# A change to a kernel

A Trainium2 kernel in raw Bass. Each change is traced through the code before it is run; then its result is given, and at the end why.

## The inputs

The reference program's inputs, by name, type and shape:

~~~text
L0_attn_x: float32 [32, 256, 128]
L0_attn_qn_w: float32 [128]
L0_attn_qn_b: float32 [128]
L0_attn_q_w: float32 [128, 128]
L0_attn_q_b: float32 [128]
L0_attn_kvn_w: float32 [128]
L0_attn_kvn_b: float32 [128]
L0_attn_kv_w: float32 [128, 256]
L0_attn_kv_b: float32 [256]
L0_attn_out_w: float32 [128, 128]
L0_attn_out_b: float32 [128]
L0_attn_ln_w: float32 [8]
L0_attn_ln_b: float32 [8]
L0_attn_rh_w: float32 [128, 1]
L0_attn_rh_b: float32 [1]
L0_ffn_routing_token: float32 [128]
L0_ffn_gamma_light: float32 [128]
L0_ffn_w1_light: float32 [128, 64]
L0_ffn_b1_light: float32 [64]
L0_ffn_w2_light: float32 [64, 128]
L0_ffn_b2_light: float32 [128]
L0_ffn_gamma_heavy: float32 [128]
L0_ffn_w1_heavy: float32 [128, 512]
L0_ffn_b1_heavy: float32 [512]
L0_ffn_w2_heavy: float32 [512, 128]
L0_ffn_b2_heavy: float32 [128]
L1_attn_W_qkv: float32 [384, 128]
L1_attn_b_qkv: float32 [384]
L1_ffn_norm_scale: float32 [128]
L1_ffn_gate_w: float32 [32, 128]
L1_ffn_gate_b: float32 [32]
L1_ffn_w1: float32 [32, 256, 128]
L1_ffn_b1: float32 [32, 256]
L1_ffn_w2: float32 [32, 128, 128]
L1_ffn_b2: float32 [32, 128]
~~~

## The kernel

This version passes the check below. Parts that the changes do not touch are left out, as marked.

~~~python
import numpy as np
import concourse.bass as bass
from concourse import mybir
from contextlib import ExitStack
F32 = mybir.dt.float32
BF16 = mybir.dt.bfloat16
I32 = mybir.dt.int32
U32 = mybir.dt.uint32
ALU = mybir.AluOpType
ACT = mybir.ActivationFunctionType
AXX = mybir.AxisListType.X
P = 128
# ... lines 13 to 97 left out
def ffn_stage(nc, core, tag, dram, clear_slots):
# ... lines 99 to 110 left out
    with ExitStack() as ctx:
# ... lines 112 to 136 left out
        cut = sb("route_cut", [NB, SEQ])
# ... lines 138 to 218 left out
        def _(pool):
# ... lines 220 to 222 left out
            pool.sem_inc(hls_used, 2)
# ... lines 224 to 233 left out
        def _(act):
            act.sem_inc(hl_ready, 2)
# ... lines 236 to 271 left out
        def _(dve):
# ... lines 273 to 391 left out
            dve.sem_inc(new_used, 1)
            dve.sem_inc(stats_used, 1)
# ... lines 394 to 416 left out
                last = pe.transpose(bank[4][0:NB, a * P:(a + 1) * P], fac_v[:, :, a], core.ident[:, :])
            last.then_inc(fac_psum, 1)
            pe.wait_ge(slots_ready, 1)
            for n, r in enumerate((slotrow, selrow)):
                for a in range(2):
                    last = pe.transpose(bank[5][:, (2 * n + a) * NB:(2 * n + a + 1) * NB], r[:, a * P:(a + 1) * P],
                                        core.ident[0:NB, 0:NB])
            last.then_inc(slots_psum, 1)
            with pe.Fori(0, NG // 2) as j:
                for u in range(2):
                    g = 2 * j + u
                    pe.wait_ge(pick_ready, g + 1)
                    for half in range(2):
                        pe.wait_ge(xr_ready, 2 * g + NQ + half + 1)
                        for t in range(QT):
                            b, a = 2 * half + t // 2, t % 2
                            last = pe.matmul(bank[0][:, b * P:(b + 1) * P], xr[:, half, t, :],
                                             pick[:, u, 2 * b + a, :], start=(a == 0), stop=(a == 1))
                        last.then_inc(xg_psum, 1)
                    for t in range(GT):
                        last = pe.transpose(bank[1 + t // 4][:, t % 4 * P:(t % 4 + 1) * P], pickw[:, u, t, :],
                                            core.ident[:, :])
                    last.then_inc(pickT_psum, 1)
                    pe.wait_ge(hls_ready, g + 1)
                    for t in range(GT):
                        last = pe.matmul(bank[6 + t // 4][:, t % 4 * P:(t % 4 + 1) * P],
                                         hls[:, u, t * P:(t + 1) * P], w2l[:, :], start=(t % 4 == 0), stop=False,
                                         skip_group_check=True)
                    last.then_inc(hls_used, 1)
                    pe.wait_ge(xg_ready, g + 1)
                    for c in range(HC):
                        if c >= 2:
                            pe.wait_ge(hh_ready, g * HC + c - 1)
                        pe.matmul(bank[4 + c % 2][:, :], w1h[:, c * P:(c + 1) * P], xg[:, :], start=True, stop=True
                                  ).then_inc(hh_psum, 1)
                    pe.wait_ge(hh_ready, g * HC + HC)
                    for b in range(GB):
                        for c in range(HC):
                            last = pe.matmul(bank[3][:, b * P:(b + 1) * P], hh[:, c, b * P:(b + 1) * P],
                                             w2h[:, c, :], start=(c == 0), stop=(c == HC - 1))
                    last.then_inc(y_psum, 1)
                    pe.wait_ge(pickT_ready, 2 * g + 2)
                    pe.wait_ge(y_ready, g + 1)
                    for t in range(GT):
                        last = pe.matmul(bank[6 + t // 4][:, t % 4 * P:(t % 4 + 1) * P], pickT[:, t, :],
                                         y[:, t // 2, :], start=False, stop=True, skip_group_check=True)
                    last.then_inc(out_psum, 1)
def attention_stage(nc, core, tag, dram):
    H, DH = 16, 8
    BT = SEQ // P
    NINE, PARTS = 9, 3
    KR = NINE * DH + PARTS
# ... lines 469 to 475 stand in the diff
    HEAD_EPS = 1e-5
    with ExitStack() as ctx:
        sb = lambda name, shape, dtype=F32: core.sb(f"{tag}_{name}", shape, dtype, ctx)
        sem = lambda name: core.sem(f"{tag}_{name}", ctx)
        bank = core.psum
        B_X, B_PROJ, B_Z, B_MAX, B_ATT, B_PV = 0, 1, 2, (3, 4), (5, 6), 7
        w = sb("w_in", [P, QKR + D])
        w_out = sb("w_out", [P, D])
        norm_w, norm_b = sb("norm_w", [P, 2]), sb("norm_b", [P, 2])
        head_w, head_b = sb("head_w", [P, 1]), sb("head_b", [P, 1])
        rh_b = sb("rh_b", [P, 1])
        bias_in = sb("bias_in_row", [1, QKR + 2 * D])
        brest = sb("bias_rest", [1, QKR + 2 * D])
        bpart = sb("bias_parts", [1, PARTS, QKR + 2 * D], BF16)
        bias = sb("bias_rows", [PARTS, QKR + 2 * D], BF16)
        ones3 = sb("ones3", [PARTS, P], BF16)
        cos, sin = sb("cos", [P, BT, DH]), sb("sin", [P, BT, DH])
        r12, nm12, sfac = sb("ln_ln_scale", [P, NT]), sb("ln_ln_shift", [P, NT]), sb("radius_factor", [P, NT])
        tmp, tmp2 = sb("tmp", [P, NT]), sb("tmp2", [P, NT])
        xn = sb("x_norm", [P, BT, D])
        xT = sb("x_norm_T", [P, BT * P])
        proj = sb("projected", [P, 2, BT, QKR + D])
        by_cos, by_sin = sb("by_cos", [P, BT, 2 * D]), sb("by_sin", [P, BT, 2 * D])
        y = sb("qk_rotated", [P, BT, 2 * D])
        centred, square = sb("centred", [P, BT, 2 * D]), by_cos
        total, total2 = sb("head_total", [P, BT, 2 * H]), sb("head_square_total", [P, BT, 2 * H])
        spread, rstd = sb("head_variance", [P, BT, 2 * H]), sb("head_rstd", [P, BT, 2 * H])
        newton = sb("newton", [P, BT, 2 * H])
        radius, eps_r = sb("radius", [P, BT]), sb("eps_over_radius2", [P, BT])
        z = sb("qk_normed", [P, BT, 2, D])
        zT, zrest = sb("qk_T", [P, 2 * SEQ]), sb("qk_T_rest", [P, 2 * SEQ])
        zpart = sb("qk_parts", [P, 2, PARTS, SEQ], BF16)
        stack_q = [sb(f"q_stack{u}", [KR, H * SEQ], BF16) for u in range(2)]
        stack_k = [sb(f"k_stack{u}", [KR, H * SEQ], BF16) for u in range(2)]
        HH = H // 2
        maxima = sb("maxima", [P, BT, H])
        mpart, mrest = sb("maxima_parts", [HH, 2, PARTS, SEQ], BF16), sb("maxima_rest", [HH, SEQ])
        v1 = sb("v_and_one", [P, 2, BT, H, VC])
        probs = sb("exps", [P, RING, CH * SEQ])
        oT = sb("attended_T", [P, QUAD, SEQ])
        inv = sb("inv_total", [P, BT, H])
        att = sb("attended", [P, BT, D])
        attT = sb("attended_all_T", [P, BT * P])
        bn_raw, bn_new = sb("bn_raw", [P, BT, 6]), sb("bn_new", [P, BT, 2])
        fence, pool_fence, fence_ready = sb("fence", [P, 1]), sb("pool_fence", [P, 2]), sem("fence_ready")
        parts_dram = nc.dram_tensor(f"{tag}_parts", (2, 2, PARTS * P, SEQ), BF16).ap()
        w_loaded, bias_ready, bias_moved, set_up = sem("w_loaded"), sem("bias_ready"), sem("bias_moved"), sem("set_up")
        sqrt_ready, bias_psum, dve_start = sem("sqrt_ready"), sem("bias_psum"), sem("dve_start")
        xn_ready, xT_psum, xT_ready = sem("xn_ready"), sem("xT_psum"), sem("xT_ready")
        proj_psum, proj_ready = sem("proj_psum"), sem("proj_ready")
        cos_done, sin_ready, rope_ready = sem("cos_done"), sem("sin_ready"), sem("rope_ready")
        total_ready, centred_ready, square_ready = sem("total_ready"), sem("centred_ready"), sem("square_ready")
# ... lines 528 to 559 left out
        def _(sp):
# ... lines 561 to 577 left out
            def step(i, u, attend, finish, maxima_, prepare):
# ... lines 579 to 587 left out
                needs = ((parts_stored[1 - u], of_parity(i + 1, 1 - u, 2)), (att_psum, NC * i)) if maxima_ else None
                if attend:
                    maxima_rows(i, u, 1, needs)
                elif maxima_:
                    for s, n in needs:
                        wait(sp, s, n)
                if maxima_:
# ... lines 595 to 607 left out
                if prepare:
# ... lines 609 to 619 left out
        def _(pool):
# ... lines 621 to 623 left out
            def step(i, u, attend, finish, maxima_, prepare):
                if maxima_:
                    wait(pool, pv_done, NC // CH * i)
# ... lines 627 to 632 left out
                if prepare:
# ... lines 634 to 646 left out
        def _(pe):
# ... lines 648 to 654 left out
            def attend_chunk(i, u, c):
                quad, kt, pair = c // 4, c // 2 % 2, c % 2
                wait(pe, exp_ready, NC * i + c - 1)
# ... lines 658 to 663 left out
            def maxima_chunk(i, u, c):
                pair, qt = c // 2, c % 2
                wait(pe, max_ready, NC * (i + 1) + c - 1)
# ... lines 667 to 673 left out
            def pv(i, u, n):
                quad, kt = n // 2, n % 2
                wait(pe, exp_ready, NC * i + 2 * n + 2)
# ... lines 677 to 713 left out
                for quad in range(QUAD):
                    last = pe.transpose(bank[B_Z][:, quad * P:(quad + 1) * P], oT[:, quad, t * P:(t + 1) * P],
                                        core.ident[:, :])
                last.then_inc(o_psum, 1)
            def attended_to_T(b):
                wait(pe, att_ready, BT * (b + 1))
                wait(pe, xT_ready, min(b + 4, NB) if isinstance(b, int) else b + 4)
                for t in range(BT):
                    last = pe.transpose(bank[B_X][:, t * P:(t + 1) * P], att[:, t, :], core.ident[:, :])
                last.then_inc(attT_psum, 1)
            def output(b):
                wait(pe, attT_ready, b + 1)
                wait(pe, proj_ready, BT * (min(b + 4, NB) if isinstance(b, int) else b + 4))
                for t in range(BT):
                    out = bank[B_PROJ][:, t * P:(t + 1) * P]
                    pe.matmul(out, attT[:, t * P:(t + 1) * P], w_out[:, :], start=True, stop=False)
                    last = pe.matmul(out, ones3[:, :], bias[:, QKR + D:], start=False, stop=True)
                last.then_inc(out_psum, 1)
            def maxima_to_T(b, half):
                wait(pe, max_ready, NC * b + NC // 2 * (half + 1))
                if half == 0:
                    wait(pe, attT_ready, b - 1)
                else:
                    wait(pe, mrest_ready, 2 * b + 1)
                for t in range(BT):
                    last = pe.transpose(bank[B_X][0:HH, t * P:(t + 1) * P], maxima[:, t, half * HH:(half + 1) * HH],
                                        core.ident[:, :])
                last.then_inc(max_psum, 1)
            def step(i, u, attend, finish, maxima_, prepare):
                if attend:
                    maxima_to_T(i, 1)
                    wait(pe, v_ready, i + 1)
                for c in range(NC + LAG):
                    if attend and c % (NC // 2) == 0 and c < NC:
                        wait(pe, max_moved[u][c * 2 // NC], of_parity(i, u, PARTS))
                    if attend and c < NC:
                        attend_chunk(i, u, c)
                    if attend and c >= 3 and c % 2 and c // 2 - 1 < NC // 2:
                        pv(i, u, c // 2 - 1)
                    if maxima_ and c >= LAG:
                        if c == LAG:
                            wait(pe, stacked[1 - u], of_parity(i + 1, 1 - u, STACK_DMAS))
                        maxima_chunk(i, 1 - u, c - LAG)
                    if finish and c in (0, 2):
                        o_to_tokens(i - 1, c // 2)
                    if prepare and c == 0:
                        x_to_T(i + 2)
                    if prepare and c in (2, 4):
                        project(i + 2, c // 2 - 1)
                    if finish and c == 4:
                        attended_to_T(i - 1)
                    if finish and c == 6:
# ... lines 766 to 772 stand in the diff
        def _(act):
            act.wait_ge(dve_start, 1)
            act.activation(tmp2[:, :], tmp[:, :], ACT.Sqrt).then_inc(sqrt_ready, 1)
            act.wait_ge(dve_start, 5)
            act.activation(sfac[:, :], tmp[:, :], ACT.Sqrt).then_inc(sqrt_ready, 1)
            act.wait_ge(set_up, 1)
            act.preload_act_table_set("natural_log_exp_and_others")
            def exps(i, u, c):
                wait(act, att_psum, NC * i + c + 1)
                wait(act, pv_done, NC // 2 * i + (c - RING) // 2 + 1)
                act.activation(probs[:, c % RING, :], bank[B_ATT[c % 2]], ACT.Exp, scale=float(1.0 / np.sqrt(DH))
                               ).then_inc(exp_ready, 1)
            def projected(b, u, t):
                wait(act, proj_psum, BT * b + t + 1)
                wait(act, v_ready, b - 1)
                act.activation(proj[:, u, t, :], bank[B_PROJ][:, 0:QKR + D], ACT.Copy).then_inc(proj_ready, 1)
            def attended(i, half):
                wait(act, pv_done, NC // 2 * i + NC // 4 * (half + 1))
                wait(act, o_psum, BT * i)
                act.activation(oT[:, 2 * half:2 * half + 2, :], bank[B_PV], ACT.Copy).then_inc(oT_ready, 1)
            def negated1(b, v, half):
                wait(act, max_psum, 2 * b + half + 1)
                wait(act, max_moved[1 - v][half], of_parity(b - 1, 1 - v, PARTS))
                act.activation(mpart[:, half, 0, :], bank[B_X][0:HH, 0:SEQ], ACT.Copy, scale=-1.0
                               ).then_inc(mpart1_ready, 1)
            def negated2(b, half):
                wait(act, mrest_ready, 2 * b + half + 1)
                act.activation(mpart[:, half, 1, :], mrest[:, :], ACT.Copy).then_inc(mpart2_ready, 1)
            def step(i, u, attend, finish, maxima_, prepare):
                b = i + 2
                if attend:
                    negated1(i, u, 1)
                for c in range(NC):
                    if attend:
# ... lines 807 to 816 stand in the diff
                    if prepare and c in (2, 4):
                        projected(b, u, c // 2 - 1)
                    if finish and c == 4:
                        wait(act, attT_psum, i)
                        act.activation(attT[:, :], bank[B_X][:, 0:BT * P], ACT.Copy).then_inc(attT_ready, 1)
                    if prepare and c == 9:
                        wait(act, centred_ready, b + 1)
                        wait(act, rope_ready, b + 1)
                        act.activation(square[:, :, :], centred[:, :, :], ACT.Square).then_inc(square_ready, 1)
                    if prepare and c == 12:
                        wait(act, spread_ready, b + 1)
                        act.activation(newton[:, :, :], spread[:, :, :], ACT.Ln).then_inc(ln_done, 1)
                        wait(act, ln_done, b + 1)
                        act.activation(rstd[:, :, :], newton[:, :, :], ACT.Exp, scale=-0.5).then_inc(rstd_ready, 1)
                    if attend and c == 10:
                        attended(i, 0)
                    if prepare and c == 15:
                        wait(act, z_psum, b + 1)
                        act.activation(zT[:, :], bank[B_Z], ACT.Identity, scale=head_w[:, :], bias=head_b[:, :]
                                       ).then_inc(zT_ready, 1)
                        wait(act, zT_ready, b + 1)
                        wait(act, parts_stored[1 - u], of_parity(b - 1, 1 - u, 2))
                        act.activation(zpart[:, :, 0, :], zT[:, :].rearrange("p (s t) -> p s t", s=2), ACT.Copy
                                       ).then_inc(part1_ready, 1)
                    if prepare and c == 15:
                        wait(act, rest_ready, b + 1)
                        act.activation(zpart[:, :, 1, :], zrest[:, :].rearrange("p (s t) -> p s t", s=2), ACT.Copy
# ... lines 844 to 849 stand in the diff
            var, mean = core.stats[:, :, 1], core.stats[:, :, 0]
            c0 = Chain(dve, dve_start)
            c0.link(dve.tensor_scalar(tmp[:, :], var, LN_EPS, None, ALU.add))
            dve.wait_ge(sqrt_ready, 1)
            c0.link(dve.reciprocal(r12[:, :], tmp2[:, :]))
            c0.link(dve.tensor_tensor(tmp2[:, :], r12[:, :], var, ALU.mult))
            c0.link(dve.tensor_tensor(tmp[:, :], r12[:, :], tmp2[:, :], ALU.mult))
            c0.link(dve.tensor_scalar(tmp[:, :], tmp[:, :], LN_EPS, None, ALU.add))
            dve.wait_ge(sqrt_ready, 2)
            c0.link(dve.reciprocal(tmp[:, :], sfac[:, :]))
            c0.link(dve.tensor_tensor(r12[:, :], r12[:, :], tmp[:, :], ALU.mult))
            c0.link(dve.scalar_tensor_tensor(nm12[:, :], mean, -1.0, r12[:, :], ALU.mult, ALU.mult))
            dve.wait_ge(w_loaded, 16 * W_LOADS)
            c0.link(dve.memset(bias_in[:, 2 * D:QKR], 0.0))
            dve.wait_ge(bias_psum, 1)
            for cols in (slice(0, 2 * D), slice(QKR, QKR + D)):
                last = dve.tensor_tensor(bias_in[:, cols], bias_in[:, cols], bank[0][0:1, cols], ALU.add)
            c0.link(last)
            for part in range(PARTS):
                left = bias_in if part == 0 else brest
                c0.link(dve.tensor_copy(bpart[:, part, :], left[:, :]))
                if part < 2:
                    c0.link(dve.tensor_tensor(brest[:, :], left[:, :], bpart[:, part, :], ALU.subtract))
            dve.sem_inc(bias_ready, 1)
            dve.tensor_scalar(w[:, 0:D], w[:, 0:D], norm_w[:, 0:1], None, ALU.mult)
            for cols in (slice(D, 2 * D), slice(QKR, QKR + D)):
                dve.tensor_scalar(w[:, cols], w[:, cols], norm_w[:, 1:2], None, ALU.mult)
            dve.memset(ones3[:, :], 1.0)
            for u in range(2):
                dve.memset(stack_q[u][:, :], 1.0)
                dve.memset(stack_k[u][:, :], 1.0)
                dve.memset(v1[:, u, :, :, :], 0.0)
            c0.link(dve.memset(fence[:, :], 0.0))
            for u in range(2):
                last = dve.memset(v1[:, u, :, :, DH:DH + 1], 1.0)
            c0.link(last)
            dve.sem_inc(set_up, 1)
            prep, fin = Chain(dve, dve_chain), Chain(dve, dve_end)
            heads = lambda a: a.rearrange("p t (h d) -> p t h d", d=DH)
            flat_heads = lambda a: a[:, :, :].rearrange("p t (h d) -> p (t h) d", d=DH)
            small = lambda a: a[:, :, :].rearrange("p t h -> p (t h)")
            per_head = lambda a: small(a).unsqueeze(2).broadcast_to([P, BT * 2 * H, DH])
            PREP_LINKS, FIN_LINKS = 10, 3
            def scale(b):
                wait(dve, xT_psum, b)
                for t in range(BT):
                    last = dve.tensor_scalar(xn[:, t, :], core.x[:, bass.ds(b * BT + t, 1), :],
                                             r12[:, bass.ds(b * BT + t, 1)], nm12[:, bass.ds(b * BT + t, 1)],
                                             ALU.mult, ALU.add)
                last.then_inc(xn_ready, 1)
            def divide(b, t):
                wait(dve, o_psum, BT * b + t + 1)
                o = bank[B_Z].rearrange("p (h c) -> p h c", c=VC)
# ... lines 903 to 907 left out
            def add_output(b):
                fin.count = b * FIN_LINKS
                wait(dve, out_psum, b + 1)
                xb = core.x[:, bass.ds(b * BT, BT), :]
                dve.tensor_tensor(xb, xb, bank[B_PROJ][:, 0:BT * P].rearrange("p (t d) -> p t d", d=D), ALU.add
                                  ).then_inc(x_ready, 1)
                wait(dve, x_ready, b + 1)
                dve.memset(fence[:, :], 0.0)
                for t in range(BT):
                    last = dve.bn_stats(bn_raw[:, t, :], core.x[:, bass.ds(b * BT + t, 1), :])
                fin.link(last)
                dve.memset(fence[:, :], 0.0)
                for t in range(BT):
                    last = dve.bn_aggr(bn_new[:, t, :], bn_raw[:, t, :])
                fin.link(last)
                fin.link(dve.tensor_scalar(core.stats[:, bass.ds(b * BT, BT), :], bn_new[:, :, :], 0.0, None, ALU.add))
            def rotate(b, u):
                wait(dve, proj_ready, BT * (b + 1))
                wait(dve, rope_ready, b)
                src, dst = heads(proj[:, u, :, 0:2 * D]), heads(by_sin[:, :, :])
                table = lambda a: a.unsqueeze(2).broadcast_to([P, BT, 2 * H, DH // 2])
                dve.tensor_tensor(dst[:, :, :, 0::2], src[:, :, :, 1::2], table(sin[:, :, 0::2]), ALU.mult)
                dve.tensor_tensor(dst[:, :, :, 1::2], src[:, :, :, 0::2], table(sin[:, :, 1::2]), ALU.mult
                                  ).then_inc(sin_ready, 1)
                prep.count = b * PREP_LINKS
                wait(dve, spread_ready, b)
                prep.link(dve.tensor_tensor(radius[:, :], proj[:, u, :, 2 * D], sfac[:, bass.ds(b * BT, BT)], ALU.mult))
                prep.link(dve.tensor_scalar(radius[:, :], radius[:, :], rh_b[:, :], 1.0 / 100.0, ALU.add, ALU.mult))
                prep.link(dve.tensor_scalar(radius[:, :], radius[:, :], 0.5, 2.0, ALU.max, ALU.min))
                prep.link(dve.scalar_tensor_tensor(eps_r[:, :], radius[:, :], 1.0 / HEAD_EPS, radius[:, :], ALU.mult,
                                                   ALU.mult))
                prep.link(dve.reciprocal(eps_r[:, :], eps_r[:, :]))
            def centre(b):
                wait(dve, rope_ready, b + 1)
                wait(dve, centred_ready, b)
                wait(dve, z_ready, b)
                prep.link(dve.tensor_reduce(small(total), flat_heads(y), AXX, ALU.add))
                dve.scalar_tensor_tensor(flat_heads(centred), per_head(total), -1.0 / DH, flat_heads(y), ALU.mult, ALU.add
                                         ).then_inc(centred_ready, 1)
            def variance(b):
                wait(dve, square_ready, b + 1)
                prep.link(dve.tensor_reduce(small(total2), flat_heads(square), AXX, ALU.add))
                for t in range(BT):
                    last = dve.tensor_scalar(spread[:, t, :], total2[:, t, :], 1.0 / DH, eps_r[:, t:t + 1], ALU.mult,
                                             ALU.add)
                last.then_inc(spread_ready, 1)
            def normalise(b):
                wait(dve, rstd_ready, b + 1)
                prep.link(dve.tensor_tensor(newton[:, :, :], spread[:, :, :], rstd[:, :, :], ALU.mult))
                prep.link(dve.scalar_tensor_tensor(newton[:, :, :], newton[:, :, :], -0.5, rstd[:, :, :], ALU.mult,
                                                   ALU.mult))
                prep.link(dve.scalar_tensor_tensor(rstd[:, :, :], newton[:, :, :], 1.5, rstd[:, :, :], ALU.add, ALU.mult))
                wait(dve, z_psum, b)
                for t in range(BT):
                    for side in range(2):
                        cols = slice(side * D, (side + 1) * D)
                        last = dve.tensor_tensor(
                            z[:, t, side, :].rearrange("p (d h) -> p h d", h=H),
                            centred[:, t, cols].rearrange("p (h d) -> p h d", d=DH),
                            rstd[:, t, side * H:(side + 1) * H].unsqueeze(2).broadcast_to([P, H, DH]), ALU.mult)
                last.then_inc(z_ready, 1)
            def maxima_chunk(i, c):
                pair, qt = c // 2, c % 2
                wait(dve, s_psum, NC * (i + 1) + c + 1)
                wait(dve, max_psum, 2 * i + 1 + c * 2 // NC)
                dve.tensor_reduce(maxima[:, qt, CH * pair:CH * (pair + 1)],
                                  bank[B_MAX[c % 2]].rearrange("p (h k) -> p h k", h=CH), AXX, ALU.max
                                  ).then_inc(max_ready, 1)
            two = lambda a: a[:, :].rearrange("p (s t) -> p s t", s=2)
            def negated1(b, half):
                wait(dve, mpart1_ready, 2 * b + half + 1)
                wait(dve, mpart3_ready, 2 * b + half)
                dve.scalar_tensor_tensor(mrest[:, :], bank[B_X][0:HH, 0:SEQ], -1.0, mpart[:, half, 0, :], ALU.mult,
                                         ALU.subtract).then_inc(mrest_ready, 1)
            def negated2(b, half):
                wait(dve, mpart2_ready, 2 * b + half + 1)
                dve.tensor_tensor(mpart[:, half, 2, :], mrest[:, :], mpart[:, half, 1, :], ALU.subtract
                                  ).then_inc(mpart3_ready, 1)
            def step(i, u, attend, finish, maxima_, prepare):
                b = i + 2
                if attend:
                    negated1(i, 1)
                    negated2(i, 1)
# ... lines 991 to 1014 stand in the diff
                if prepare:
                    wait(dve, part2_ready, b + 1)
                    dve.tensor_tensor(zpart[:, :, 2, :], two(zrest), zpart[:, :, 1, :], ALU.subtract
                                      ).then_inc(part3_ready, 1)
                if not isinstance(i, int) or i + 3 < NB:
                    scale(b + 1)
            scale(0)
            run(dve, step)
def moe_stage(nc, core, tag, dram):
    E, TOPK, FF = 32, 4, P
    LIMIT, ALPHA, EPS = 7.0, 1.702, 1e-5
    NQ = 4
    TQ = NT // NQ
    ST = QUARTER_SLOT_TILES
    GS = 4
    NS = NQ * ST // GS
    NTG = NT // GS
    IPG = GS * TOPK
    NE = NT * E
    ROUND = float(2 ** 23)
    with ExitStack() as ctx:
        sb = lambda name, shape, dtype=F32, c=None: core.sb(f"{tag}_{name}", shape, dtype, c or ctx)
        sem = lambda name: core.sem(f"{tag}_{name}", ctx)
        bank, flat = core.psum, core.all_psum
        w1 = sb("w1", [P, E * 2 * FF])
        w2 = sb("w2", [P, E * D])
        gate_w = sb("gate_w", [P, E])
        gate_b = sb("gate_b", [P, GS, E])
        nscale = sb("norm_scale", [P, 1])
        b1 = sb("b1_rows", [3, E * 2 * FF], BF16)
        b2 = sb("b2_rows", [3, E * D], BF16)
        ones3 = sb("ones3", [3, P], BF16)
        xs_all = sb("x_scaled", [P, NT, D])
        pos = sb("pos", [P, NT, TOPK], I32)
        weight = sb("weight", [P, NT, TOPK])
        keep = sb("keep_scale", [P, NT])
        kshift = sb("keep_shift", [P, NT])
        tile_expert = sb("tile_expert", [1, NQ * ST], I32)
        w_loaded, b_loaded = sem("w_loaded"), sem("b_loaded")
        w_ready, b_ready, b_moved = sem("w_ready"), sem("b_ready"), sem("b_moved")
        dve_done, sqrt_ready, scales_ready = sem("dve_done"), sem("sqrt_ready"), sem("scales_ready")
        xr_ready, xr_kept = sem("xr_ready"), sem("xr_kept")
        xT_psum, xT_ready, gate_psum = sem("xT_psum"), sem("xT_ready"), sem("gate_psum")
        logits_used = sem("logits_used")
        top_ready, exp_ready, member_ready = sem("top_ready"), sem("exp_ready"), sem("member_ready")
        rank_psum, route_ready, expert_psum = sem("rank_psum"), sem("route_ready"), sem("expert_psum")
        expert_row, expert_moved = sem("expert_row"), sem("expert_moved")
        B1_COLS, B2_COLS = E * 2 * FF // P, E * D // P
        with ExitStack() as c2:
            sb2 = lambda name, shape, dtype=F32: sb(name, shape, dtype, c2)
            rs, nm = sb2("rms_scale", [P, NT]), sb2("rms_shift", [P, NT])
            tmp, tmp2, r1 = sb2("tmp", [P, NT]), sb2("tmp2", [P, NT]), sb2("ln_scale", [P, NT])
# ... lines 1067 to 1161 left out
            def _(dve):
# ... lines 1163 to 1187 left out
                dve.sem_inc(b_ready, 1)
# ... lines 1189 to 1197 left out
                dve.sem_inc(logits_used, 2)
# ... lines 1199 to 1375 left out
        def _(pe):
            pe.sem_inc(xsT_psum, 2)
# ... lines 1378 to 1439 left out
        def _(act):
            act.preload_act_table(ACT.Silu)
            act.sem_inc(y_ready, 2)
# ... lines 1443 to 1481 left out
        def _(dve):
            c = Chain(dve, dve_chain)
            dve.sem_inc(hw_ready, 1)
            dve.sem_inc(lin_ready, 2)
            dve.sem_inc(combined, 2)
# ... lines 1487 to 1542 left out
def retention_stage(nc, core, tag, dram):
# ... lines 1544 to 1546 left out
    BT = SEQ // P
    with ExitStack() as ctx:
# ... lines 1549 to 1576 left out
        sum_psum, prod_done, out_done = sem("sum_psum"), sem("prod_done"), sem("out_done")
# ... lines 1578 to 1580 left out
            sp.dma_start(braw[:, :], dram["b_qkv"].rearrange("(p n) -> p n", p=P)).then_inc(b_loaded, 16)
            sp.dma_start(w[:, :], dram["W_qkv_t"]).then_inc(w_loaded, 16)
            sp.dma_start(upto[:, :], dram["upto"]).then_inc(w_loaded, 16)
            sp.dma_start(cos[:, :, :], dram["cos"]).then_inc(w_loaded, 16)
            sp.dma_start(sin[:, :, :], dram["sin"]).then_inc(w_loaded, 16)
            sp.wait_ge(b_ready, 1)
            for part in range(3):
                sp.dma_start(bias[part:part + 1, :], bpart[:, part, :]).then_inc(b_moved, 16)
            sp.wait_ge(b_moved, 48)
        W_LOADS = 4
        @block.vector
        def _(dve):
            var, mean = core.stats[:, :, 1], core.stats[:, :, 0]
            c = Chain(dve, dve_done)
            c.link(dve.tensor_scalar(tmp[:, :], var, LN_EPS, None, ALU.add))
            dve.wait_ge(sqrt_ready, 1)
            c.link(dve.reciprocal(r1[:, :], tmp2[:, :]))
            c.link(dve.scalar_tensor_tensor(nm[:, :], mean, -1.0, r1[:, :], ALU.mult, ALU.mult))
            dve.memset(ones3[:, :], 1.0)
            dve.memset(ones[:, :], 1.0)
            dve.wait_ge(b_loaded, 16)
            for part in range(3):
                left = braw if part == 0 else brest
                c.link(dve.tensor_copy(bpart[:, part, :], left[:, :]))
                if part < 2:
                    c.link(dve.tensor_tensor(brest[:, :], left[:, :], bpart[:, part, :], ALU.subtract))
            dve.sem_inc(b_ready, 1)
            dve.wait_ge(w_loaded, 16 * W_LOADS)
            c.link(dve.memset(fence[:, :], 0.0))
            before, PER_BATCH = c.count, 6
            def scale(b, u):
                if not (isinstance(b, int) and b < 2):
                    dve.wait_ge(xT_psum, b - 1)
                for t in range(BT):
                    last = dve.tensor_scalar(xn[:, u, t, :], core.x[:, bass.ds(b * BT + t, 1), :],
                                             r1[:, bass.ds(b * BT + t, 1)], nm[:, bass.ds(b * BT + t, 1)],
                                             ALU.mult, ALU.add)
                last.then_inc(xn_ready, 1)
            def rotated_half(b, u):
                dve.wait_ge(qkv_ready, b + 2)
                dve.wait_ge(rope_ready, b + 1)
                heads = lambda a: a.rearrange("p t (h d) -> p t h d", d=DH)
                table = lambda a: a.unsqueeze(2).broadcast_to([P, BT, 2 * H, HALF])
                src, dst = heads(qkv[:, u, :, 0:2 * D]), heads(by_sin[:, :, :])
                dve.tensor_tensor(dst[:, :, :, 0:HALF], src[:, :, :, HALF:], table(sin[:, :, 0:HALF]), ALU.mult)
                dve.tensor_tensor(dst[:, :, :, HALF:], src[:, :, :, 0:HALF], table(sin[:, :, HALF:]), ALU.mult
                                  ).then_inc(sin_ready, 1)
            def finish(b, u):
                c.count = before + b * PER_BATCH
                for t in range(BT):
                    dve.wait_ge(sum_psum, BT * b + t + 1)
                    sums = flat[:, (4 + 2 * t) * 512:(6 + 2 * t) * 512].rearrange("p (h e d) -> p h e d", h=H, e=DH)
                    q = qk[:, u, t, 0:D].rearrange("p (h d) -> p h d", d=DH).unsqueeze(2).broadcast_to([P, H, DH, DH])
# ... lines 1634 to 1640 stand in the diff
                c.link(dve.tensor_tensor(core.x[:, bass.ds(b * BT, BT), :], core.x[:, bass.ds(b * BT, BT), :],
                                         acc[:, :, :], ALU.add))
                dve.memset(fence[:, :], 0.0)
                for t in range(BT):
                    last = dve.bn_stats(bn_raw[:, t, :], core.x[:, bass.ds(b * BT + t, 1), :])
                c.link(last)
                dve.memset(fence[:, :], 0.0)
                for t in range(BT):
                    last = dve.bn_aggr(bn_new[:, t, :], bn_raw[:, t, :])
                c.link(last)
# ... lines 1651 to 1657 stand in the diff
            scale(1, 1)
            rotated_half(0, 0)
            with dve.Fori(0, NB // 2 - 1) as j:
                for u in range(2):
                    rotated_half(2 * j + u + 1, 1 - u)
                    scale(2 * j + u + 2, u)
                    finish(2 * j + u, u)
            rotated_half(NB - 1, 1)
            finish(NB - 2, 0)
            finish(NB - 1, 1)
        @block.gpsimd
        def _(pool):
            pool.wait_ge(set_up, 1)
            pool.wait_ge(w_loaded, 16 * W_LOADS)
            heads = lambda a: a.rearrange("p t (h d) -> p t h d", d=DH)
            with pool.Fori(0, NB // 2) as j:
                for u in range(2):
                    b = 2 * j + u
                    pool.wait_ge(qkv_ready, b + 2)
                    pool.tensor_tensor(heads(by_cos[:, :, :]), heads(qkv[:, u, :, 0:2 * D]),
                                       cos[:, :, :].unsqueeze(2).broadcast_to([P, BT, 2 * H, DH]), ALU.mult
# ... lines 1679 to 1685 stand in the diff
                        k = qk[:, u, t, D:2 * D].rearrange("p (h d) -> p h d", d=DH).unsqueeze(2)
                        v = qkv[:, u, t, 2 * D:].rearrange("p (h e) -> p h e", e=DH).unsqueeze(3)
                        last = pool.tensor_tensor(kv[:, u, t, :].rearrange("p (h e d) -> p h e d", h=H, e=DH),
                                                  k.broadcast_to([P, H, DH, DH]), v.broadcast_to([P, H, DH, DH]),
                                                  ALU.mult)
                    last.then_inc(kv_ready, 1)
        @block.scalar
        def _(act):
            act.wait_ge(dve_done, 1)
            act.activation(tmp2[:, :], tmp[:, :], ACT.Sqrt).then_inc(sqrt_ready, 1)
            act.preload_act_table(ACT.Copy)
            with act.Fori(0, NB // 2) as j:
                for u in range(2):
                    b = 2 * j + u
                    act.wait_ge(xT_psum, b + 1)
                    act.activation(xT[:, u, :], bank[u][:, 0:BT * P], ACT.Copy).then_inc(xT_ready, 1)
                    act.wait_ge(qkv_psum, b + 1)
                    act.wait_ge(kv_ready, b + 1)
                    for t in range(BT):
                        last = act.activation(qkv[:, u, t, :], bank[2 + t][:, 0:3 * D], ACT.Copy)
                    last.then_inc(qkv_ready, 1)
        @block.tensor
        def _(pe):
            pe.wait_ge(b_moved, 48)
            pe.wait_ge(set_up, 1)
            def project(b, u):
                pe.wait_ge(xn_ready, b + 1)
                for t in range(BT):
                    last = pe.transpose(bank[u][:, t * P:(t + 1) * P], xn[:, u, t, :], core.ident[:, :])
                last.then_inc(xT_psum, 1)
                pe.wait_ge(xT_ready, b + 1)
                pe.wait_ge(qkv_ready, b + 1)
                for t in range(BT):
                    pe.matmul(bank[2 + t][:, 0:3 * D], xT[:, u, t * P:(t + 1) * P], w[:, :], start=True, stop=False)
                    last = pe.matmul(bank[2 + t][:, 0:3 * D], ones3[:, :], bias[:, :], start=False, stop=True)
                last.then_inc(qkv_psum, 1)
# ... lines 1722 to 1728 stand in the diff
                            pe.matmul(bank[4 + 2 * t + h], ones[:, :], kv[:, u, s, cols], start=(s == 0), stop=False)
                        last = pe.matmul(bank[4 + 2 * t + h], upto[:, :], kv[:, u, t, cols], start=(t == 0), stop=True)
                    last.then_inc(sum_psum, 1)
            project(0, 0)
            with pe.Fori(0, NB // 2 - 1) as j:
                for v in range(2):
                    project(2 * j + 1 + v, 1 - v)
                    running_sums(2 * j + v, v)
            project(NB - 1, 1)
            running_sums(NB - 2, 0)
            running_sums(NB - 1, 1)
def store_stage(nc, core, out_dram):
    with ExitStack() as ctx:
        stored = core.sem("stored", ctx)
        block = ctx.enter_context(nc.Block())
        CH = 8
        @block.sync
        def _(sp):
            for c in range(NT // CH):
                sp.dma_start(out_dram[c * CH * P:(c + 1) * CH * P, :].rearrange("(n p) d -> p n d", p=P),
                             core.x[:, c * CH:(c + 1) * CH, :]).then_inc(stored, 16)
            sp.wait_ge(stored, 16 * (NT // CH))
            sp.wait_ge(core.slots_zeroed, 16 * SLOT_CHUNKS)
def build(nc, ins, out, stages):
    f = {k: v for k, v in ins.items()}
    x_dram = f["L0_attn_x"].rearrange("b n d -> (b n) d")
    out_dram = out.rearrange("b n d -> (b n) d")
    ffn = {k[len("L0_ffn_"):]: v for k, v in f.items() if k.startswith("L0_ffn_")}
    moe = {k[len("L1_ffn_"):]: v for k, v in f.items() if k.startswith("L1_ffn_")}
    moe["before"], moe["partition_no"] = f["before"], f["partition_no"]
    att = {k[len("L0_attn_"):]: v for k, v in f.items() if k.startswith("L0_attn_")}
    att["pair_cos"], att["pair_sin"] = f["pair_cos"], f["pair_sin"]
    ret = {k: f[k] for k in ("cos", "sin", "upto")}
    ret["W_qkv_t"], ret["b_qkv"] = f["L1_attn_W_qkv_t"], f["L1_attn_b_qkv"]
    with ExitStack() as ctx:
        core = Core(nc, ctx)
        load_stage(nc, core, x_dram, f, clear_slots=(1 not in stages))
        core.end_stage()
        if 1 in stages:
            ffn_stage(nc, core, "ffn_a", ffn, clear_slots=True)
            core.end_stage()
        if 2 in stages:
            attention_stage(nc, core, "att", att)
            core.end_stage()
        if 3 in stages:
            ffn_stage(nc, core, "ffn_b", ffn, clear_slots=False)
            core.end_stage()
        if 4 in stages:
            moe_stage(nc, core, "moe_a", moe)
            core.end_stage()
        if 5 in stages:
            retention_stage(nc, core, "ret", ret)
# ... lines 1781 to 1827 left out
~~~

## The check

Each version is built for the chip and then run in the instruction-level simulator with its race detector on. The run must end, and the outputs must be finite and agree with the reference within bounds. A version can fail by a data race, a semaphore race, a deadlock, NaN or inf, wrong values, a read of memory that it has not written, or a refusal by the build. The simulator fills memory that was never written with NaN and refuses most reads of bytes that still belong to an earlier tile.

## Change 1, to the kernel above

~~~diff
--- before.py
+++ after.py
@@ -469,7 +469,7 @@
     CH = 2
     NC = H * BT // CH
     RING = 8
-    LAG = 4
+    LAG = 8
     QUAD = 4
     VC = 32
     QKR = 2 * D + 1
@@ -766,7 +766,7 @@
                         output(i - 1)
                     if prepare and c == 15:
                         z_to_T(i + 2)
-                    if maxima_ and c == 13:
+                    if maxima_ and c == LAG + NC // 2:
                         maxima_to_T(i + 1, 0)
             run(pe, step)
         @block.scalar
@@ -807,10 +807,6 @@
                         exps(i, u, c)
                     if attend and c == 0:
                         negated2(i, 1)
-                    if maxima_ and c == 13:
-                        negated1(i + 1, 1 - u, 0)
-                    if maxima_ and c == 14:
-                        negated2(i + 1, 0)
                     if prepare and c == 0:
                         wait(act, xT_psum, b + 1)
                         act.activation(xT[:, :], bank[B_X][:, 0:BT * P], ACT.Copy).then_inc(xT_ready, 1)
@@ -844,6 +840,9 @@
                                        ).then_inc(part2_ready, 1)
                 if attend:
                     attended(i, 1)
+                if maxima_:
+                    negated1(i + 1, 1 - u, 0)
+                    negated2(i + 1, 0)
             run(act, step)
         @block.vector
         def _(dve):
@@ -991,24 +990,24 @@
                 if finish:
                     for t in range(BT):
                         divide(i - 1, t)
+                if prepare:
+                    rotate(b, u)
+                if finish:
+                    add_output(i - 1)
                 for c in range(NC):
                     if maxima_:
                         maxima_chunk(i, c)
                     if prepare and c == 0:
-                        rotate(b, u)
-                    if finish and c == 2:
-                        add_output(i - 1)
-                    if prepare and c == 4:
                         centre(b)
-                    if prepare and c == 7:
+                    if prepare and c == 3:
                         variance(b)
-                    if prepare and c == 10:
+                    if prepare and c == 6:
                         normalise(b)
-                    if maxima_ and c == 11:
+                    if maxima_ and c == 10:
                         negated1(i + 1, 0)
                     if maxima_ and c == 12:
                         negated2(i + 1, 0)
-                    if prepare and c == 13:
+                    if prepare and c == 9:
                         wait(dve, part1_ready, b + 1)
                         wait(dve, part3_ready, b)
                         dve.tensor_tensor(two(zrest), two(zT), zpart[:, :, 0, :], ALU.subtract).then_inc(rest_ready, 1)
@@ -1634,7 +1633,7 @@
                     dve.tensor_tensor(prod[:, t, :].rearrange("p (h e d) -> p h e d", h=H, e=DH), sums, q, ALU.mult
                                       ).then_inc(prod_done, 1)
                 for t in range(BT):
-                    dve.wait_ge(prod_done, BT * b + t + 1 + BT)
+                    dve.wait_ge(prod_done, BT * b + t + 2 + BT)
                     last = dve.tensor_reduce(acc[:, t, :], prod[:, t, :].rearrange("p (n d) -> p n d", d=DH), AXX,
                                              ALU.add)
                     c.link(last)
@@ -1651,7 +1650,7 @@
                 c.link(dve.tensor_scalar(core.stats[:, bass.ds(b * BT, BT), :], bn_new[:, :, :], 0.0, None, ALU.add))
             dve.sem_inc(rope_ready, 1)
             dve.sem_inc(qkv_ready, 1)
-            dve.sem_inc(prod_done, BT)
+            dve.sem_inc(prod_done, BT + 1)
             dve.sem_inc(kv_ready, 2)
             dve.sem_inc(set_up, 1)
             scale(0, 0)
@@ -1679,7 +1678,7 @@
                                        ).then_inc(cos_done, 1)
                     pool.wait_ge(cos_done, b + 1)
                     pool.wait_ge(sin_ready, b + 1)
-                    pool.wait_ge(prod_done, BT * b)
+                    pool.wait_ge(prod_done, BT * b + 1)
                     pool.tensor_tensor(qk[:, u, :, :], by_cos[:, :, :], by_sin[:, :, :], ALU.add).then_inc(rope_ready, 1)
                     pool.wait_ge(rope_ready, b + 2)
                     for t in range(BT):
@@ -1722,7 +1721,7 @@
             def running_sums(b, u):
                 pe.wait_ge(kv_ready, b + 3)
                 for t in range(BT):
-                    pe.wait_ge(prod_done, BT * b + t + 1)
+                    pe.wait_ge(prod_done, BT * b + t + 2)
                     for h in range(KV // 512):
                         cols = slice(h * 512, (h + 1) * 512)
                         for s in range(t):
~~~

### Trace

1. The hunks, in order.
   - `LAG` 4→8 in the attention stage.
   - PE: `maxima_to_T(i + 1, 0)` moves from c 13 to c = LAG+8 (bank B_X, `max_psum`).
   - ACT: `negated1/negated2(i+1, …, 0)` leave c 13/14 (`mpart`, `mpart1_ready`, `mpart2_ready`).
   - ACT: the same two go to the end of the step, after `attended(i, 1)`.
   - DVE: `rotate` and `add_output` go before the chunk loop. `centre`, `variance`, `normalise` go to c 0, 3, 6. `zrest` goes to c 9 and `negated1` to c 10; `negated2` stays at 12.
   - Retention: `prod_done` starts at BT+1, and its DVE, Pool and PE thresholds rise by one.

2. Sizes. `oT` is transposed in P-column blocks, two tokens tiles per batch, so BT = 2 (`bank[B_Z]` of 512 columns holds 2·SEQ = 512). NC = 16·2//2 = 16. PE's loop is `range(NC + LAG)` = 24 trips; maxima chunks 0..15 fall at c = 8..23, and `maxima_to_T` falls at c = 16, inside the loop. No buffer is sized by LAG in the printed lines.

3. Does `maxima_to_T(i+1, 0)` at c = 16 read complete data? It waits `max_ready` ≥ 16(i+1)+8, which is DVE chunks 0..7. Chunk c writes heads 2·(c//2) and the next, so those chunks give heads 0..7 for both qt, exactly `half*HH:(half+1)*HH`. PE has issued chunks 0..8 by then, and DVE needs only chunk 7. The read is covered.

4. Is B_X free at c = 16? `x_to_T` at c 0 is evacuated by ACT at c 0; the output path's `attended_to_T` waits `xT_ready`, and half 0 waits `attT_ready` ≥ b−1 = i, which ACT gives at c 4. In step 0 that threshold is 0, so the wait is empty, and the xT evacuation must be ordered through `project`; its body is left out. The move to later in the queue does not remove any such order. After it, half 1 of the next step waits `mrest_ready` ≥ 2b+1, given by DVE after reading B_X, and DVE itself waited ACT's `mpart1_ready`. Two readers and the next writer are therefore in a chain, with no PSUM collision.

5. Could ACT's late `negated1` deadlock DVE? DVE at c 10 waits `mpart1_ready`; ACT reaches it only after its c 15 blocks, the second of which waits `rest_ready` from DVE. DVE produces `rest_ready` at c 9, before the c 10 wait. In the old position 13 it would have closed a cycle; at 9 it does not. ACT then waits `attended(i,1)`: `pv_done` 8i+8, from pv(7) at PE c = 17, which needs `exp_ready` 16i+16, given before ACT's c 15 block. `max_psum` ≥ 2i+3 comes at PE c = 16.

6. Does PE reach c = 17 without DVE past c 10? PE chunk k waits `max_ready` 16(i+1)+k−1. Chunk 9 at c 17 needs DVE chunks 0..7. DVE chunk 9 needs `s_psum` of chunk 9, then `part1_ready`, from ACT after `z_psum`. PE's `z_to_T` at c 15 needs `normalise` at DVE c 6, after chunk 6, issued at PE c 14. Each need lies earlier in PE's order.

7. The middle of the same cycle. ACT c 9 runs exps(9), then waits `centred_ready`. DVE `centre` follows chunk 0, issued at PE c 8, which needs exp 7. PE c 11 needs exp 10, after ACT's square: available. DVE `variance` follows chunk 3, PE c 11, and waits `square_ready`: given. ACT c 12 waits `spread_ready`: given after that. PE c 14 needs exps 12 and 13 (count 13), past ACT's c 12 block, and its chunk 6 needs DVE chunk 4, after `variance`. With LAG 8 every wait points back.

8. `rotate` and `add_output` ahead of all chunks. `rotate` waits `proj_ready` BT(i+3): PE `project` at c 2, 4 and ACT `projected` at c 2, 4, neither needing a maxima chunk of this step. `add_output(i−1)` waits `out_psum` i from PE c 6, which waits `attT_ready` i (ACT c 4), fed by `att_ready` from `divide`, still earlier on DVE. PE first needs a current-step DVE chunk at c 10 (chunk 2, count 1). So DVE's blocking up front holds nobody that it waits for.

9. Are any DVE data orders lost with the intervening chunks? The Trainium skill's VectorE page warns that the drain does not make a same-engine read after write safe; here semaphores carry it. `total` is read after `prep.link`; `total2` and `eps_r` likewise go through links; `centred` reaches `normalise` through ACT's `square_ready`, `spread_ready`, `rstd_ready`; core.x reaches `bn_stats` through the `x_ready` wait. `prep` links count 5+1+1+3 = 10 = PREP_LINKS, order unchanged; `fin` has 3 and its own semaphore. The body of Chain is left out, but the sequence of links within each chain is the same.

10. `zrest` at c 9 against old readers: ACT's part 2 copy was awaited by DVE at the previous step's end (`part2_ready`), and the explicit `part3_ready` b wait covers DVE's own reader. `negated1` still waits `mpart3_ready` 2(i+1), the previous half.

11. `mpart` half 0 overwrite: `max_moved[u][0]` ≥ of_parity(i, u, PARTS) waits for batch i's row moves, issued without needing this step's later work. SP's lines are partly omitted; `mpart3_ready` still comes once per half in the same order, and no printed DVE wait depends on an SP DMA. ACT's `parts_stored[1-u]` wait concerns batch b−1, the previous round. Closed for the printed lines.

12. Edge steps. With `prepare` but no `attend`, `maxima_` alone still runs DVE c 10/12 against ACT's end-of-step pair, in the same relative order. Without `prepare`, ACT skips the z blocks and reaches `negated1` sooner. Without `maxima_`, both sides skip.

13. Retention counts, BT = 2. After the product of tile t in batch b, `prod_done` = 3+2b+t+1 = 2b+t+4. DVE's wait is 2b+t+2+2, equal. PE's bank reuse needs the product of b−1, tile t: 3+2(b−1)+t+1 = 2b+t+2, equal. Pool's qk reuse needs all of b−2: 3+2(b−2)+2 = 2b+1, equal. At b = 0 the thresholds 2, 3 and 1 are met by the initial 3. All increments are DVE's, so no wait gains a second source.

14. No new operand, dtype or buffer appears, so build refusal has no source. The riskiest change is ACT's `negated1` behind `rest_ready`; the line `if prepare and c == 9` placed before `c == 10` closes it. A pass is the forecast, with residual doubt from SP's, Pool's and PE's omitted lines.

Verdict before the run: it passes the check (chance of passing: 87 in 100).

### Result

The version passed the check.

## Why change 1 passed

A near version deadlocked:

~~~text
DeadlockException: Deadlock detected!
simulate(): machine quiescent with 28 timeline(s) still parked — deadlock:
  core 0 I-1887: parked on SemWait { wait: SyncWait { sync_type: semaphore, id: 192, ant_name: Some("att_mpart3_ready"), wait_mode: sem_ge_imm, wait_value: Some(1), wait_reg: None }, receive_overhead_ns: 0 }
  core 0 I-2115: parked on SemWait { wait: SyncWait { sync_type: semaphore, id: 161, ant_name: Some("att_proj_ready"), wait_mode: sem_ge_imm, wait_value: Some(6), wait_reg: None }, receive_overhead_ns: 8 }
[cut]
~~~

From that version to this one:

~~~diff
--- before.py
+++ after.py
@@ -1008,5 +1008,5 @@
                     if maxima_ and c == 12:
                         negated2(i + 1, 0)
-                    if prepare and c == 11:
+                    if prepare and c == 9:
                         wait(dve, part1_ready, b + 1)
                         wait(dve, part3_ready, b)
~~~

The weakest place is the handshake between ACT and DVE late in the attention step. ACT now runs `negated1(i + 1, 1 - u, 0)` at the step's end, behind `wait(act, rest_ready, b + 1)` in its c 15 work. DVE gives `rest_ready` under `if prepare and c == 9:` and waits for that call's `mpart1_ready` only at c 10, in its own `negated1(i + 1, 0)`. Chunk 9 comes from PE trip 17, which needs nothing that ACT issues after that wait.

The near version had `c == 11`. DVE then stopped at c 10 for `mpart1_ready`, which ACT posts only after `rest_ready`, still ahead of DVE: a cycle.

The printed part of the message does not name that pair. It shows `att_mpart3_ready` waiting for 1 and `att_proj_ready` for 6. Both fit a stop at i = -1: no half of the maxima has been finished, and projections stop at 4. The printed waiters are likely victims, probably on queues whose bodies are left out. The deciding rule, in-order queues with each wait before its own increment, comes from the code.

The trace in hindsight. The forecast was right. Step 5 decided it: `rest_ready` at c 9 precedes the c 10 wait.

Step 7 is false twice. "PE c 11 needs exp 10, after ACT's square": the wait is for 16i + 10, ending with `exps` at c 9, which ACT issues before the square. "exps 12 and 13 (count 13), past ACT's c 12 block": count 13 ends with `exps` at c 12, issued before that block. Both errors are harmless.

Step 11 is false in "no printed DVE wait depends on an SP DMA": `mpart1_ready` comes after ACT's `max_moved` wait on row moves, which SP's `maxima_rows` call, its body left out, appears to issue.

Steps 4, 9 and 11 rested on left-out lines; the simulator found no fault there. Chip: not run.

To carry over. When one engine's half of a two-engine exchange moves to the end of a step, list every wait now ahead of it and check that none of those needs anything that the partner issues after its own first wait in the exchange.
